# A change to a kernel

A Trainium2 kernel in raw Bass. Each change is traced through the code before it is run; then its result is given, and at the end why.

## The inputs

The reference program's inputs, by name, type and shape:

~~~text
x: float32 [4, 512, 256]
ctx_1024: float32 [4, 1024, 256]
mask_1x1xSxS2_ik0: int32 [1, 1, 512, 1024]
L0_attn_w_qkv: float32 [256, 3072]
L0_attn_w_o: float32 [1024, 256]
L0_attn_log_p: float32 [16, 1, 1]
L0_attn_log_a: float32 [16, 1, 1]
L0_attn_w1: float32 [32, 32]
L0_attn_b1: float32 [32]
L0_attn_w2: float32 [32, 16]
L0_attn_b2: float32 [16]
L0_xattn_Wq: float32 [256, 256]
L0_xattn_Wk: float32 [256, 256]
L0_xattn_Wv: float32 [256, 256]
L0_xattn_Wo: float32 [256, 256]
L0_xattn_bo: float32 [256]
L0_ffn_Wq: float32 [256, 512]
L0_ffn_Wk: float32 [256, 512]
L0_ffn_Ws: float32 [256, 40]
L0_ffn_Wd: float32 [256, 40]
L0_ffn_Wv: float32 [5, 256, 64]
L0_ffn_Wo: float32 [5, 64, 256]
L1_attn_W_qkv: float32 [768, 256]
L1_attn_W_o: float32 [256, 256]
L1_xattn_w_q: float32 [256, 256]
L1_xattn_b_q: float32 [256]
L1_xattn_w_k: float32 [256, 256]
L1_xattn_b_k: float32 [256]
L1_xattn_w_v: float32 [256, 256]
L1_xattn_b_v: float32 [256]
L1_xattn_w_o: float32 [256, 256]
L1_xattn_b_o: float32 [256]
L1_ffn_gate_w: float32 [32, 256]
L1_ffn_gate_bias: float32 [32]
L1_ffn_w_gate: float32 [32, 128, 256]
L1_ffn_w_up: float32 [32, 128, 256]
L1_ffn_w_down: float32 [32, 256, 128]
L1_ffn_sh_gate: float32 [256, 256]
L1_ffn_sh_up: float32 [256, 256]
L1_ffn_sh_down: float32 [256, 256]
~~~

## The kernel

This version passes the check below. Parts that the changes do not touch are left out, as marked.

~~~python
import numpy as np
import concourse.bass as bass
from concourse import mybir
from contextlib import ExitStack
F32 = mybir.dt.float32
BF16 = mybir.dt.bfloat16
I32 = mybir.dt.int32
ALU = mybir.AluOpType
ACT = mybir.ActivationFunctionType
AX = mybir.AxisListType
P = 128
B, S, DM = 4, 512, 256
NI = S // P
KD = DM // P
CTX = 1024
BANK = 512
NEG = -1e30
MASKED = -float(2 ** 30)
STAGES = "ABCDEF"
def rope_half_tables():
    d = 64
    inv = (1.0 / 10000.0 ** (np.arange(0, d, 2, dtype=np.float32) / np.float32(d))).astype(np.float32)
    ang = np.outer(np.arange(S, dtype=np.float32), inv).astype(np.float32)
    ang = np.concatenate([ang, ang], -1).T
    cos, sin = np.cos(ang.astype(np.float64)), np.sin(ang.astype(np.float64))
    sin[: d // 2] = -sin[: d // 2]
    return np.tile(cos, (2, 1)).astype(np.float32), np.tile(sin, (2, 1)).astype(np.float32)
def rope_pair_tables():
    d = 16
    inv = (np.float32(10000.0) ** (np.arange(0, d, 2, dtype=np.float32) / np.float32(d))).astype(np.float32)
    ang = (np.arange(S, dtype=np.float32)[:, None] / inv[None, :]).astype(np.float32)
    ang = np.repeat(ang, 2, axis=1).T
    cos, sin = np.cos(ang.astype(np.float64)), np.sin(ang.astype(np.float64))
    sin[0::2] = -sin[0::2]
    return np.tile(cos, (8, 1)).astype(np.float32), np.tile(sin, (8, 1)).astype(np.float32)
class Chain:
    def __init__(self, eng, sem):
        self.eng, self.sem, self.n = eng, sem, 0
    def link(self, ins):
        self.n += 1
        ins.then_inc(self.sem, 1)
        self.eng.wait_ge(self.sem, self.n)
class Steps:
    def __init__(self, eng, bars, clears):
        self.eng, self.bars, self.clears, self.k = eng, bars, clears, 0
    def end(self):
        k = self.k % 3
        self.k += 1
        self.eng.drain().then_inc(self.bars[k], 1)
        self.eng.wait_ge(self.bars[k], 5)
        if self.clears:
            self.eng.sem_clear(self.bars[(k - 1) % 3])
    def end_round(self, sems=()):
        self.end()
        if self.clears:
            for s in sems:
                self.eng.sem_clear(s)
        self.end()
        while self.k % 3:
            self.end()
class Attn16:
    def __init__(self, name, nk, causal, masked, rope, cross):
        self.name, self.nk, self.causal, self.masked, self.rope, self.cross = name, nk, causal, masked, rope, cross
        self.nj = nk // P
        self.halves = nk // BANK
        if cross:
            self.tiles = [("k", t, f) for t in range(2) for f in range(self.halves)] + [("q", 0, 0), ("q", 1, 0)]
            self.moves = [("out", "k", 0), ("in", "k", 0), ("out", "k", 1), ("out", "q", 0), ("in", "q", 0), ("in", "k", 1),
                          ("out", "q", 1), ("in", "q", 1)]
        else:
            self.tiles = [(kind, t, 0) for t in range(2) for kind in "kq"]
            self.moves = [(way, kind, t) for t in range(2) for way in ("out", "in") for kind in "kq"]
        self.step = 2 if rope else 1
        self.banks_deep = 4 if cross else 6 // self.step
        if causal:
            self.s_tiles = [(i, 0, (i + 1) * P) for i in range(NI)]
            self.units = [[j] for j in range(self.nj)]
        else:
            self.s_tiles = [(i, f * BANK, BANK) for i in range(NI) for f in range(self.halves)]
            self.units = [[2 * u, 2 * u + 1] for u in range(self.nj // 2)]
    def bank(self, e):
        return 2 + e % 4 if self.cross else self.step * e % 6
NH = 16
HD = 16
NE, NSH = 32, 2
WARM_LN, WARM_T, WARM_STACK = 22, 6, 22
NRING = 6
CB = Attn16("B", CTX, False, False, False, True)
CD = Attn16("D", S, True, False, True, False)
CE = Attn16("E", CTX, False, True, False, True)
CFG = {"B": CB, "D": CD, "E": CE}
QPART = [0, 0, 1, 0, 1, 2]
KPART = [0, 1, 0, 2, 1, 0]
KR = 6 * HD
KST = KR + 3
Y_BANKS = [0, 1, 4, 5]
def decoder(nc, io, out, rounds=B):
    ctx = ExitStack()
    with ctx:
        def sb(name, shape, dt=F32):
            return ctx.enter_context(nc.sbuf_tensor(name, shape, dt))
        def sem(name):
            s = ctx.enter_context(nc.semaphore(name))
            counting.append(s)
            return s
# ... lines 106 to 111 left out
        identb = sb("identb", [P, P], BF16)
        caus = sb("caus", [P, P], BF16)
# ... lines 114 to 136 left out
        NWIN = 528
# ... lines 138 to 143 left out
        WCOLS = 3712
        wbuf = sb("wbuf", [P, 2, WCOLS])
        ps = ctx.enter_context(nc.psum_tensor("ps", [P, 8, BANK], F32))
        bars = [ctx.enter_context(nc.semaphore(f"phase{k}")) for k in range(3)]
        setup_loaded = ctx.enter_context(nc.semaphore("setup_loaded"))
        setup_dve = ctx.enter_context(nc.semaphore("setup_dve"))
        setup_pool_sem = ctx.enter_context(nc.semaphore("setup_pool"))
        setup_pe_sem = ctx.enter_context(nc.semaphore("setup_pe"))
        setup_act = ctx.enter_context(nc.semaphore("setup_act"))
        ctx_loaded = sem("ctx_loaded")
        x_stored = sem("x_stored")
        dve_chain = sem("dve_chain")
        pool_chain = sem("pool_chain")
        ln_var = sem("ln_var")
        ln_pow = sem("ln_pow")
        ln_xn = sem("ln_xn")
        ln_tr = sem("ln_tr")
        ln_T = sem("ln_T")
        w_loaded = {s: sem(f"w_loaded_{s}") for s in "BCDE"}
        sm = {}
        for c in CFG:
            if c in STAGES:
                for n in ("proj", "val", "split", "v_mm", "v_up", "v_zero", "part_out", "stack_in0", "stack_in1", "s_mm", "s_max",
                          "m_parts", "m_mm", "m_row", "st_mm", "exp", "pv", "o_up", "den_mm", "den_up", "recip", "o_norm", "y_mm"):
                    sm[c, n] = sm["B", n] if c == "D" and "B" in STAGES else sem(f"{n}_{c}")
        def scope(fn):
            with ExitStack() as inner:
                return fn(lambda name, shape, dt=F32: inner.enter_context(nc.sbuf_tensor(name, shape, dt)))
        NVAL = 4
        def attn16_mem(sb2):
            m = {}
            m["QS"] = sb2("QS", [P, NH, S], BF16)
            m["KS"] = sb2("KS", [P, NH, CTX], BF16)
            m["VP"] = sb2("VP", [P, CTX // P, NH, 32])
            m["val"] = sb2("val", [P, NVAL, BANK])
# ... lines 179 to 192 left out
        qd = nc.dram_tensor("qparts", (3, 2, P, S), BF16, kind="Internal").ap()
        kd = nc.dram_tensor("kparts", (3, 2, P, CTX), BF16, kind="Internal").ap()
        WIDTH = {"B": 2560, "D": 3584, "E": 2560, "C": 3616}
        ORDER = [s for s in "BCDE" if s in STAGES]
        slot_of = {s: n % 2 for n, s in enumerate(ORDER)}
        def W(stage, first, cols):
            return wbuf[:, slot_of[stage], first:first + cols]
        def ln_dve(dve, ch, n):
# ... lines 201 to 212 left out
            for i in range(NI):
                nc.vector.tensor_scalar(xn[:, i, :], x[:, i, :], mv[:, i, 0:1], rstd[:, i:i + 1],
                                        ALU.subtract, ALU.mult).then_inc(ln_xn, 1)
        def ln_pool(pool, n):
            pool.wait_ge(ln_var, n + 1)
            nc.gpsimd.tensor_tensor(rstd[:, :], mv[:, :, 1], half[:, :], ALU.pow).then_inc(ln_pow, 1)
        def keep_warm(count, bank=7):
            for _ in range(count):
                nc.tensor.matmul(ps[:, bank, :], identb[:, :], mneg[:, 0, 0:BANK], start=True, stop=True)
        def ln_pe(pe, n):
            for i in range(NI):
                pe.wait_ge(ln_xn, NI * n + i + 1)
                for k in range(KD):
                    last = nc.tensor.transpose(ps[:, k, i * P:(i + 1) * P], xn[:, i, k * P:(k + 1) * P], ident[:, :])
            last.then_inc(ln_tr, 1)
        def ln_act(act, n):
            act.wait_ge(ln_tr, n + 1)
            for k in range(KD):
                last = nc.scalar.activation(xnT[:, k, :], ps[:, k, :], ACT.Copy)
            last.then_inc(ln_T, 1)
        def a16_sp(sp, c):
# ... lines 234 to 236 left out
            for way, kind, t in c.moves:
                dram, parts, stack = (qd, m["QP"], m["QS"]) if kind == "q" else (kd, m["KP"], m["KS"])
                n = S if kind == "q" else c.nk
                if way == "out":
                    last = max(e for e, tile in enumerate(c.tiles) if tile[:2] == (kind, t))
                    sp.wait_ge(g("split"), last + 1)
                    outs += 1
                    sp.dma_start(dram[:, t, :, 0:n].rearrange("a p n -> p a n"), parts[:, :, t, 0:n]).then_inc(g("part_out"), 16)
                    continue
                sp.wait_ge(g("part_out"), 16 * outs)
                for r in range(6):
                    src = dram[(QPART if kind == "q" else KPART)[r], t, :, 0:n].rearrange("(e d) n -> d e n", d=HD)
                    sp.dma_start(stack[HD * r:HD * r + HD, 8 * t:8 * t + 8, 0:n], src).then_inc(g(f"stack_in{t}"), 16)
        def a16_pool(pool, ch, c):
            m = M16
            ch.link(nc.gpsimd.memset(m["VP"][:, :, :, :], 0.0))
            ch.link(nc.gpsimd.memset(m["VP"][:, :, :, HD:HD + 1], 1.0))
            nc.gpsimd.memset(m["KS"][KR:KST, :, 0:c.nk], 1.0).then_inc(sm[c.name, "v_zero"], 1)
            for q in range(3):
                pool.wait_ge(sm[c.name, "recip"], NI * (q + 1))
                nc.gpsimd.tensor_tensor(m["ON"][:, q, :], m["OT"][:, q, :], m["rec"][:, :], ALU.mult).then_inc(sm[c.name, "o_norm"], 1)
        def a16_pe(pe, c, n):
            m = M16
            g = lambda s: sm[c.name, s]
            src = ctxT if c.cross else xnT
            nw = 4 if c.rope else 2
            wq, wk = 0, (2 if c.rope else 1) * KD * DM
            wv = nw * KD * DM
            wo = wv + KD * DM
            pe.wait_ge(w_loaded[c.name], 16)
            if c.cross:
                pe.wait_ge(ctx_loaded, 16)
            def project(e):
                kind, t, f = c.tiles[e]
                if e >= c.banks_deep:
                    pe.wait_ge(g("val"), e - c.banks_deep + 1)
                for v in range(c.step):
                    base = (wq if kind == "q" else wk) + v * KD * DM
                    for k in range(KD):
                        rhs = xnT[:, k, :] if kind == "q" else src[:, k, f * BANK:(f + 1) * BANK]
                        last = nc.tensor.matmul(ps[:, c.bank(e) + v, :], W(c.name, base + k * DM + t * P, P), rhs,
                                                start=(k == 0), stop=(k == KD - 1))
                last.then_inc(g("proj"), 1)
            def values(j):
                if j >= 2:
                    pe.wait_ge(g("v_up"), j - 1)
                for e in range(2):
                    jt = 2 * j + e
                    o = ps[:, 6 + j % 2, e * DM:(e + 1) * DM]
                    for k in range(KD):
                        last = nc.tensor.matmul(o, src[:, k, jt * P:(jt + 1) * P],
                                                W(c.name, wv + k * DM, DM), start=(k == 0), stop=(k == KD - 1 and not c.masked))
                    if c.masked:
                        last = nc.tensor.matmul(o, ones[:, :], bvE[0:1, :], start=False, stop=True)
                last.then_inc(g("v_mm"), 1)
            if c.cross:
                for e in range(4):
# ... lines 294 to 298 left out
                    project(e)
            else:
                keep_warm(WARM_LN)
                ln_pe(pe, n)
                keep_warm(WARM_T)
                pe.wait_ge(ln_T, n + 1)
                for e in range(4):
                    project(e)
                values(0)
            for j in range(1, c.nj // 2):
                values(j)
            pe.wait_ge(g("v_up"), c.nj // 2)
            pe.wait_ge(g("v_zero"), 1)
            pe.wait_ge(g("val"), len(c.tiles))
            keep_warm(WARM_STACK)
            ns, nu = len(c.s_tiles), len(c.units)
            def scores(h, tiles):
                if h % 8 == 0 and 0 in tiles:
                    pe.wait_ge(g(f"stack_in{h // 8}"), 12 * 16)
                for e in tiles:
                    s = h * ns + e
                    i, f, w = c.s_tiles[e]
                    if s >= 2:
                        pe.wait_ge(g("s_max"), s - 1)
                    o = ps[:, s % 2, 0:w]
                    plain = not (c.causal or c.masked)
                    last = nc.tensor.matmul(o, m["QS"][0:KR, h, i * P:(i + 1) * P], m["KS"][0:KR, h, f:f + w],
                                            start=True, stop=plain)
                    if c.causal:
                        last = nc.tensor.matmul(ps[:, s % 2, i * P:(i + 1) * P], identb[:, :], caus[:, :], start=False, stop=True)
                    if c.masked:
                        last = nc.tensor.matmul(o, identb[:, :], mneg[:, i, f:f + w], start=False, stop=True)
                    last.then_inc(g("s_mm"), 1)
            def max_row(h):
                pe.wait_ge(g("m_parts"), h + 1)
                if h:
                    pe.wait_ge(g("m_row"), h)
                if h >= 6 and h % 4 == 2:
                    pe.wait_ge(g("den_up"), (h - 2) // 4)
                for i in range(NI):
                    last = nc.tensor.matmul(ps[KR:KST, 7, i * P:(i + 1) * P], m["nmp"][:, h % 2, i, :], identb[:, :],
                                            start=True, stop=True)
                last.then_inc(g("m_mm"), 1)
            def scores_t(h, u):
                gu = h * nu + u
                if u == 0:
                    pe.wait_ge(g("m_row"), h + 1)
                if gu >= 2:
                    pe.wait_ge(g("exp"), gu - 1)
                for e, j in enumerate(c.units[u]):
                    q0 = j * P if c.causal else 0
                    o = ps[:, 2 + 2 * (gu % 2) + e, 0:S - q0]
                    plain = not (c.causal or c.masked)
                    last = nc.tensor.matmul(o, m["KS"][0:KST, h, j * P:(j + 1) * P], m["QS"][0:KST, h, q0:S],
                                            start=True, stop=plain)
                    if c.causal:
                        last = nc.tensor.matmul(o[:, 0:P], identb[:, :], causT[:, :], start=False, stop=True)
                    if c.masked:
                        last = nc.tensor.matmul(o, identb[:, :], mnegT[:, j, :], start=False, stop=True)
                last.then_inc(g("st_mm"), 1)
            def weighted(h, u):
                gu = h * nu + u
                pe.wait_ge(g("exp"), gu + 1)
                if h % 4 == 0 and u == 0 and h:
                    pe.wait_ge(g("o_up"), h // 4)
                for e, j in enumerate(c.units[u]):
                    q0 = j * P if c.causal else 0
                    r = 32 * (h % 4)
                    last = nc.tensor.matmul(ps[r:r + 32, 6, q0:S], m["VP"][:, j, h, :], m["PT"][:, gu % 2, e, 0:S - q0],
                                            start=(j == 0), stop=(j == c.nj - 1), tile_position=(0, r))
                last.then_inc(g("pv"), 1)
            def denominators(q):
                pe.wait_ge(g("o_up"), q + 1)
                nc.tensor.matmul(ps[:, 7, :], selden[:, :], m["OT"][:, q, :], start=True, stop=True).then_inc(g("den_mm"), 1)
            scores(0, range(ns))
            scores(1, range(ns))
# ... lines 375 to 396 left out
            for i in range(NI):
                pe.wait_ge(g("o_norm"), 3 + i + 1)
                nc.tensor.matmul(ps[:, Y_BANKS[i], 0:DM], m["ON"][:, 3, i * P:(i + 1) * P],
                                 W(c.name, wo + 3 * DM, DM), start=False, stop=True).then_inc(g("y_mm"), 1)
        def a16_act(act, c, n):
            m = M16
            g = lambda s: sm[c.name, s]
            def val(e):
                kind, t, f = c.tiles[e]
                act.wait_ge(g("proj"), e + 1)
                if e >= NVAL:
                    act.wait_ge(g("split"), e - NVAL + 1)
                o = m["val"][:, e % NVAL, :]
                if c.masked:
                    nc.scalar.activation(o, ps[:, c.bank(e), :], ACT.Identity, bias=(bqE if kind == "q" else bkE)[:, t:t + 1]).then_inc(g("val"), 1)
                else:
                    nc.scalar.activation(o, ps[:, c.bank(e), :], ACT.Copy).then_inc(g("val"), 1)
            def values(j):
                act.wait_ge(g("v_mm"), j + 1)
                nc.scalar.activation(m["VP"][:, 2 * j:2 * j + 2, :, 0:HD],
                                     ps[:, 6 + j % 2, :].rearrange("p (j h d) -> p j h d", j=2, d=HD), ACT.Copy).then_inc(g("v_up"), 1)
            if c.cross:
                for e in range(4):
                    val(e)
            ln_act(act, n)
            act.wait_ge(g("v_zero"), 1)
            values(0)
            if c.cross:
# ... lines 425 to 429 left out
            def row(h):
                act.wait_ge(g("m_mm"), h + 1)
                nc.scalar.activation(m["QS"][KR:KST, h, :], ps[KR:KST, 7, :], ACT.Copy).then_inc(g("m_row"), 1)
            def denominators(q):
                act.wait_ge(g("den_mm"), q + 1)
                if q:
                    act.wait_ge(g("recip"), NI * q)
                nc.scalar.activation(m["den"][:, :], ps[:, 7, :], ACT.Copy).then_inc(g("den_up"), 1)
            row(0)
            for h in range(NH):
                for u in range(nu):
                    gu = h * nu + u
                    act.wait_ge(g("st_mm"), gu + 1)
                    if gu >= 2:
                        act.wait_ge(g("pv"), gu - 1)
                    n = len(c.units[u])
                    w = S - c.units[u][0] * P if c.causal else S
                    b0 = 2 + 2 * (gu % 2)
                    nc.scalar.activation(m["PT"][:, gu % 2, 0:n, 0:w], ps[:, b0:b0 + n, 0:w], ACT.Exp,
                                         scale=HD ** -0.5).then_inc(g("exp"), 1)
                    if u == 0 and h >= 5 and h % 4 == 1:
                        denominators(h // 4 - 1)
# ... lines 452 to 454 left out
        def a16_dve(dve, ch, c):
            m = M16
            g = lambda s: sm[c.name, s]
            def parts(dst, src, rest, last_sem):
                ch.link(nc.vector.tensor_copy(dst(0), src))
                ch.link(nc.vector.tensor_tensor(rest, src, dst(0), ALU.subtract))
                ch.link(nc.vector.tensor_copy(dst(1), rest))
                nc.vector.tensor_tensor(dst(2), rest, dst(1), ALU.subtract).then_inc(last_sem, 1)
            for e, (kind, t, f) in enumerate(c.tiles):
                if c.rope:
                    dve.wait_ge(g("proj"), e + 1)
                    b0 = c.bank(e)
                    if e >= 1:
                        dve.wait_ge(g("split"), e)
                    ch.link(nc.vector.tensor_tensor(m["rope"][:, :], ps[:, b0 + 1, :], sinD[:, :], ALU.mult))
                    ch.link(nc.vector.tensor_tensor(m["val"][:, e % NVAL, :], ps[:, b0, :], cosD[:, :], ALU.mult))
                    nc.vector.tensor_tensor(m["val"][:, e % NVAL, :], m["val"][:, e % NVAL, :], m["rope"][:, :], ALU.add).then_inc(g("val"), 1)
                dve.wait_ge(g("val"), e + 1)
                if c.masked and kind == "q":
                    ch.link(nc.vector.tensor_tensor(m["val"][:, e % NVAL, :], m["val"][:, e % NVAL, :], live[:, :], ALU.mult))
                if e >= 1:
                    dve.wait_ge(g("split"), e)
                dst = (lambda a: m["QP"][:, a, t, :]) if kind == "q" else (lambda a: m["KP"][:, a, t, f * BANK:(f + 1) * BANK])
                parts(dst, m["val"][:, e % NVAL, :], m["rest"][:, :], g("split"))
            ns, nu = len(c.s_tiles), len(c.units)
            def recip(q, i):
                if i == 0:
                    dve.wait_ge(g("den_up"), q + 1)
                    if q:
                        dve.wait_ge(g("o_norm"), q)
                t = slice(i * P, (i + 1) * P)
                nc.vector.reciprocal(m["rec"][:, t], m["den"][:, t]).then_inc(g("recip"), 1)
            def maxima(h, q=None):
                for e, (i, f, w) in enumerate(c.s_tiles):
                    s = h * ns + e
                    dve.wait_ge(g("s_mm"), s + 1)
                    nc.vector.tensor_reduce(m["mx"][:, h % 2, i, f // BANK:f // BANK + 1], ps[:, s % 2, 0:w], AX.X, ALU.max).then_inc(g("s_max"), 1)
                    if q is not None and e < NI:
                        recip(q, e)
                dve.wait_ge(g("s_max"), (h + 1) * ns)
                if c.halves == 2:
                    ch.link(nc.vector.tensor_tensor(m["nm"][:, :], m["mx"][:, h % 2, :, 0], m["mx"][:, h % 2, :, 1], ALU.max))
                    ch.link(nc.vector.tensor_scalar(m["nm"][:, :], m["nm"][:, :], -1.0, None, ALU.mult))
                else:
                    ch.link(nc.vector.tensor_scalar(m["nm"][:, :], m["mx"][:, h % 2, :, 0], -1.0, None, ALU.mult))
                if h >= 2:
                    dve.wait_ge(g("m_mm"), h - 1)
                parts(lambda a: m["nmp"][:, h % 2, :, a], m["nm"][:, :], m["nr"][:, :], g("m_parts"))
                dve.wait_ge(g("m_parts"), h + 1)
# ... lines 504 to 526 left out
        EXTRA = {}
        SETUP_MORE = {}
        def named(prefix, *names):
            if prefix in STAGES:
                for n in names:
                    sm[prefix, n] = sem(f"{n}_{prefix}")
        def spread(ap, axis, shape):
            return ap.unsqueeze(axis).broadcast_to(shape)
        def top_mask(ch, v, groups, n, keep, c1, c2, mask):
            shape = [P, groups, n, n]
            other, own = spread(v, 2, shape), spread(v, 3, shape)
            earlier = spread(tri[:, 0:n, 0:n], 1, shape)
            ch.link(nc.vector.tensor_tensor(c1, other, own, ALU.is_gt))
            ch.link(nc.vector.tensor_tensor(c2, other, own, ALU.is_equal))
            ch.link(nc.vector.tensor_tensor(c2, c2, earlier, ALU.mult))
            ch.link(nc.vector.tensor_tensor(c1, c1, c2, ALU.add))
            ch.link(nc.vector.tensor_reduce(mask, c1, AX.X, ALU.add))
            ch.link(nc.vector.tensor_scalar(mask, mask, keep - 0.5, None, ALU.is_lt))
        CH, CW, CN = 8, 64, 5
# ... lines 546 to 568 left out
        MC = scope(c_mem)
        C_Q, C_K, C_G, C_X, C_O = 0, 1024, 2048, 2208, 2848
        KT_AE = [P, P, CN * CW - 2 * P]
        def c_pe(pe, _, n, st):
# ... lines 573 to 597 left out
            def scores(s):
                h, i = divmod(s, NI)
                if s >= 2:
                    pe.wait_ge(g("exp"), s - 1)
                r = CW * (h % 2)
                nc.tensor.matmul(ps[:, s % 2, :], m["qk"][r:r + CW, h // 2, i * P:(i + 1) * P], m["qk"][r:r + CW, 4 + h // 2, :],
                                 start=True, stop=True).then_inc(g("s_mm"), 1)
            def turn(s):
                pe.wait_ge(g("exp"), s + 1)
                if s >= 2:
                    pe.wait_ge(g("pt_up"), s - 1)
                for j in range(NI):
                    last = nc.tensor.transpose(ps[:, 2 + s % 2, j * P:(j + 1) * P], m["Pr"][:, s % 2, j * P:(j + 1) * P], ident[:, :])
                last.then_inc(g("tr"), 1)
            def weighted(h):
                pe.wait_ge(g("pt_up"), NI * (h + 1))
                pe.wait_ge(g("v_up"), NI)
                if h % 2 == 0 and h >= 4:
                    pe.wait_ge(g("o_up"), h // 2 - 1)
                r = CW * (h % 2)
                for j in range(NI):
                    last = nc.tensor.matmul(ps[r:r + CW, 4 + (h // 2) % 2, :], m["V"][:, j, h * CW:(h + 1) * CW], m["PT"][:, h % 2, j, :],
                                            start=(j == 0), stop=(j == NI - 1), tile_position=(0, r))
                last.then_inc(g("pv"), 1)
            def back(q):
                pe.wait_ge(g("o_up"), q + 1)
                if q >= 2:
                    pe.wait_ge(g("attn"), q - 1)
                for i in range(NI):
                    last = nc.tensor.transpose(ps[:, 6 + q % 2, i * P:(i + 1) * P], m["OT"][:, q % 2, i * P:(i + 1) * P], ident[:, :])
                last.then_inc(g("ob_mm"), 1)
# ... lines 629 to 668 left out
            def up(s):
                h, i = divmod(s, NI)
                act.wait_ge(g("tr"), s + 1)
                if h >= 2:
                    act.wait_ge(g("pv"), h - 1)
                nc.scalar.activation(m["PT"][:, h % 2, :, i * P:(i + 1) * P],
                                     ps[:, 2 + s % 2, :].rearrange("p (j q) -> p j q", j=NI), ACT.Copy).then_inc(g("pt_up"), 1)
# ... lines 676 to 690 left out
        POOL_MIX = 2
        DVE_E = 3
        def mix(eng, ch, i):
            m = MC
            k = 1 if eng is nc.gpsimd else 0
            shape = [P, CH, CW]
            dst = m["V"][:, i, :].rearrange("p (h k) -> p h k", h=CH)
            for e in range(CN):
                gate = spread(m["sg"][:, i, 0:CH * CN].rearrange("p (h e) -> p h e", e=CN)[:, :, e], 2, shape)
                val = spread(m["xv"][:, i, e * CW:(e + 1) * CW], 1, shape)
                o = dst if e == 0 else m["tmp"][:, k, :].rearrange("p (h k) -> p h k", h=CH)
                ch.link(eng.tensor_tensor(o, val, gate, ALU.mult))
                if e:
                    add = eng.tensor_tensor(dst, dst, o, ALU.add)
                    if e < CN - 1:
                        ch.link(add)
            add.then_inc(sm["C", "v_up"], 1)
        def add_pair(eng, ch, q, experts, done, n=0):
            m = MC
# ... lines 710 to 713 left out
                ch.link(eng.tensor_tensor(t, m["at"][:, :, :].rearrange("p i (h k) -> p i h k", h=2), pick, ALU.mult))
# ... lines 715 to 720 left out
            return n
        def c_pool(pool, ch, n, st):
            g = lambda s: sm["C", s]
            pool.wait_ge(g("gated"), 1)
            pool.wait_ge(g("xv_up"), NI)
            for i in range(NI - POOL_MIX, NI):
                mix(nc.gpsimd, ch, i)
            added = 0
            for q in range(CH // 2):
                pool.wait_ge(g("attn"), q + 1)
                added = add_pair(nc.gpsimd, ch, q, range(CN) if q < CH // 2 - 1 else range(DVE_E, CN), g("ae_pool"), added)
        def c_dve(dve, ch, n, st):
# ... lines 733 to 744 left out
            def maximum(s):
                dve.wait_ge(g("s_mm"), s + 1)
                ch.link(nc.vector.tensor_reduce(m["nm"][:, s:s + 1], ps[:, s % 2, :], AX.X, ALU.max))
                nc.vector.tensor_scalar(m["nm"][:, s:s + 1], m["nm"][:, s:s + 1], -(CW ** -0.5), None, ALU.mult).then_inc(g("negm"), 1)
            def pair(q):
                dve.wait_ge(g("pv"), 2 * q + 2)
                if q >= 2:
                    dve.wait_ge(g("ob_mm"), q - 1)
                nc.vector.tensor_copy(m["OT"][:, q % 2, :], ps[:, 4 + q % 2, :]).then_inc(g("o_up"), 1)
                ch.link(nc.vector.reciprocal(m["rden"][:, :, 2 * q:2 * q + 2], m["den"][:, :, 2 * q:2 * q + 2]))
                dve.wait_ge(g("ob_mm"), q + 1)
                if q:
                    dve.wait_ge(g("ae_pool"), CN * q)
                for i in range(NI):
                    last = nc.vector.tensor_tensor(m["at"][:, i, :].rearrange("p (h k) -> p h k", h=2),
                                                   ps[:, 6 + q % 2, i * P:(i + 1) * P].rearrange("p (h k) -> p h k", h=2),
                                                   spread(m["rden"][:, i, 2 * q:2 * q + 2], 2, [P, 2, CW]), ALU.mult)
                last.then_inc(g("attn"), 1)
            dve.wait_ge(g("xv_up"), NI)
            for s in range(CH * NI):
                h, i = divmod(s, NI)
                maximum(s)
                if s < NI - POOL_MIX:
                    mix(nc.vector, ch, s)
                if i == 3 and h >= 2 and h % 2 == 0:
                    pair(h // 2 - 1)
            pair(CH // 2 - 1)
            dve.wait_ge(g("attn"), CH // 2)
            add_pair(nc.vector, ch, CH // 2 - 1, range(DVE_E), g("ae_dve"))
            for i in range(NI):
                dve.wait_ge(g("y_mm"), i + 1)
                ch.link(nc.vector.tensor_tensor(x[:, i, :], x[:, i, :], ps[:, 4 + i, 0:DM], ALU.add))
        EXTRA["C"] = dict(pe=c_pe, act=c_act, dve=c_dve, pool=c_pool, sp=lambda *a: None)
        named("F", "lg_mm", "lg_exp", "comb", "ct_mm", "ct_up", "gu_mm", "silu", "gu", "down")
        if "F" in STAGES:
            w_in = [sem(f"w_in{k}_F") for k in range(NRING)]
# ... lines 781 to 801 left out
        MF = scope(f_mem)
        ahead = sem("ahead")
        def load_ahead(sp, b, signal):
            sp.dma_start(M1["x"][:, :, :], io["x"][bass.ds(b, 1), :, :].rearrange("o (t p) d -> p (o t) d", p=P)).then_inc(signal, 16)
            sp.dma_start(M1["w"][:, :, :], io["wA"].rearrange("(k p) c -> p k c", p=P)).then_inc(signal, 16)
            sp.dma_start(M1["wo"][:, :, :], io["woA"].rearrange("(k p) c -> p k c", p=P)).then_inc(signal, 16)
        def f_sp(sp, b, *_):
            for e in range(NE + NSH):
                if e >= NRING:
                    sp.wait_ge(sm["F", "down"], e - NRING + 1)
                sp.dma_start(MF["w"][:, e % NRING, :], io["wF"][e]).then_inc(w_in[e % NRING], 16)
                if e == NRING - 1:
                    load_ahead(sp, b + 1, ahead)
            sp.wait_ge(ahead, 3 * 16)
        def f_pe(pe, _, n, st):
# ... lines 817 to 824 left out
            def up(e):
                pe.wait_ge(w_in[e % NRING], 16 * (e // NRING + 1))
                if e >= 2:
                    pe.wait_ge(g("gu"), e - 1)
                for v in range(2):
                    for k in range(KD):
# ... lines 831 to 842 left out
            def down(e):
                pe.wait_ge(g("gu"), e + 1)
                for i in range(NI):
                    last = nc.tensor.matmul(ps[:, 6 + i // 2, (i % 2) * DM:(i % 2 + 1) * DM], m["gu"][:, e % 2, i * P:(i + 1) * P],
                                            m["w"][:, e % NRING, 2 * DM:3 * DM], start=(e == 0 and i % 2 == 0),
                                            stop=(e == NE + NSH - 1), skip_group_check=True)
                last.then_inc(g("down"), 1)
# ... lines 850 to 854 left out
        def f_act(act, _, n, st):
# ... lines 856 to 859 left out
            for e in range(NE + NSH):
# ... lines 861 to 864 left out
                if e >= 2:
                    act.wait_ge(g("gu"), e - 1)
                nc.scalar.activation(m["si"][:, e % 2, :], ps[:, e % 2, :], ACT.Silu).then_inc(g("silu"), 1)
        def f_dve(dve, ch, n, st):
# ... lines 869 to 902 left out
            for e in range(NE + NSH):
# ... lines 904 to 906 left out
                if e < NSH:
                    nc.vector.tensor_tensor(m["gu"][:, e % 2, :], m["si"][:, e % 2, :], ps[:, 2 + e % 2, :], ALU.mult).then_inc(g("gu"), 1)
                else:
                    ch.link(nc.vector.tensor_tensor(m["tm"][:, :], m["si"][:, e % 2, :], ps[:, 2 + e % 2, :], ALU.mult))
                    nc.vector.tensor_tensor(m["gu"][:, e % 2, :], m["tm"][:, :], ps[:, 4 + e % 2, :], ALU.mult).then_inc(g("gu"), 1)
                    dve.wait_ge(g("gu"), e + 1)
            dve.wait_ge(g("down"), NE + NSH)
            for i in range(NI):
                ch.link(nc.vector.tensor_tensor(x[:, i, :], x[:, i, :], ps[:, 6 + i // 2, (i % 2) * DM:(i % 2 + 1) * DM], ALU.add))
        EXTRA["F"] = dict(pe=f_pe, act=f_act, dve=f_dve, pool=lambda *a: None, sp=f_sp)
        AH, AW = 16, 64
        SA_R = [4, 2, 1, 1]
        CH_R = [4, 4, 4, 4]
        CHUNKS = [(i, r) for i in range(NI) for r in range(0, 16, CH_R[i])]
        NCHUNK = len(CHUNKS)
        CH_MAX = max(CH_R[i] * (i + 1) * P for i in range(NI))
        HB = [0, 1, 6]
        BACK = 399
        sk = [nc.dram_tensor(f"scores_kerple{i}", (2 * AH, P, (i + 1) * P), F32, kind="Internal").ap() for i in range(NI)]
        named("A", "rot", "qk_mm", "qk_up", "e_mm", "e_up", "out0", "out1", "out2", "out3", "cmb0", "cmb1", "fin0", "fin1", "fin2", "fin3",
              "w1", "gelu", "w2", "mixed", "negm", "exp", "prob", "tr", "pt_up", "pv", "ot_up", "y_mm", "y_up")
        KT_A = AH * AW // P
        AC = 3 * AH * AW
        TRI_L = [(i + 1) * P for i in range(NI)]
        def a1_mem(sb2):
            m = dict(both)
            m["qk"] = sb2("a_qk", [P, 16, S])
            m["rot"] = sb2("a_rot", [P, 2, S])
            m["w"] = sb2("a_w", [P, KD, AC])
            m["x"] = sb2("a_x", [P, NI, DM])
            sb2("a_apart", [P, CH_MAX * 3 // 2])
            m["Ss"] = sb2("a_Ss", [P, 4 * sum(TRI_L)])
            return m
        def a2_mem(sb2):
            m = dict(both)
            m["PT"] = sb2("a_PT", [P, NI, 16, P])
            m["cmb"] = sb2("a_cmb", [P, 2, 2, CH_MAX])
            m["fin"] = sb2("a_fin", [P, 4, CH_MAX])
            hid2 = sb2("a_hid", [P, BANK])
            m["hid"] = [xn[:, 0:2, :].rearrange("p a c -> p (a c)"), xn[:, 2:4, :].rearrange("p a c -> p (a c)"), hid2[:, :]]
            m["OT"] = spare[:, KT_A * DM:KT_A * (DM + P)].rearrange("p (t c) -> p t c", t=KT_A)
            m["nm"] = sb2("a_nm", [P, 4, 16])
            m["den"] = sb2("a_den", [P, 4, 16])
            return m
        def a_mem(sb2):
            both.update(V=sb2("a_V", [P, NI, AH * AW]), wo=spare[:, 0:KT_A * DM].rearrange("p (t c) -> p t c", t=KT_A))
            return scope(a1_mem), scope(a2_mem)
        spare = wbuf[:, 1, :]
        both = {}
        M1, M2 = scope(a_mem)
        def chunk(n):
            i, r = CHUNKS[n]
            return i, r, CH_R[i], (i + 1) * P
        A_UNITS = [(n, f, q) for n, (i, _) in enumerate(CHUNKS) for q in range(0, CH_R[i], SA_R[i]) for f in range(2)]
        A_TURNS = [[(q, j) for q in range(0, CH_R[i], 4) for j in range(i + 1)] for i, _ in CHUNKS]
        UNITS_TO = [sum(u[0] < n for u in A_UNITS) for n in range(NCHUNK + 1)]
        TURNS_TO = [sum(len(t) for t in A_TURNS[:n]) for n in range(NCHUNK + 1)]
        ROWS_TO = [sum(CH_R[i] for i, _ in CHUNKS[:n]) for n in range(NCHUNK + 1)]
        TILE_END = [max(n for n in range(NCHUNK) if CHUNKS[n][0] == i) for i in range(NI)]
        kt_ready = ctx.enter_context(nc.semaphore("kt_ready"))
        kt_act = ctx.enter_context(nc.semaphore("kt_act"))
        kt_dve = ctx.enter_context(nc.semaphore("kt_dve"))
        kt_out = ctx.enter_context(nc.semaphore("kt_out"))
        first_loaded = ctx.enter_context(nc.semaphore("first_loaded"))
        def a_sp(sp, _, n, st):
            g = lambda s: sm["A", s]
            def load(c):
                i, r, R, L = chunk(c)
                rows = sk[i].rearrange("r (f g q) j -> g r f (q j)", f=2, g=4)
                part = slice(r * L, (r + R) * L)
                for u in range(4):
                    sp.dma_start(M2["cmb"][32 * u:32 * u + 32, c % 2,
                                 :, 0:R * L], rows[u, :, :, part]).then_inc(g(f"cmb{c % 2}"), 16)
                if c >= 4:
                    sp.wait_ge(g("tr"), TURNS_TO[c - 3])
                rows = sk[i][0:AH].rearrange("h (g q) j -> g h (q j)", g=8)
                sp.dma_start(M2["fin"][:, c % 4, 0:R * L], rows[:, :, part]).then_inc(g(f"fin{c % 4}"), 16)
            for grp in range(16):
                hq, i = divmod(grp, NI)
                L = (i + 1) * P
# ... lines 987 to 1001 left out
        def a_pe(pe, _, n, st):
# ... lines 1003 to 1005 left out
            HW = AH * AW
# ... lines 1007 to 1036 left out
            def up(k):
                c, f, q = A_UNITS[k]
                i, _, _, L = chunk(c)
                if k == UNITS_TO[c]:
                    pe.wait_ge(g(f"cmb{c % 2}"), 16 * 4 * (c // 2 + 1))
                if k >= 3:
                    pe.wait_ge(g("gelu"), k - 2)
                R = SA_R[i]
                nc.tensor.matmul(ps[:, HB[k % 3], 0:R * L], w1A[:, :], m["cmb"][:, c % 2, f, q * L:(q + R) * L],
                                 start=True, stop=True).then_inc(g("w1"), 1)
            def down(k):
                c, f, q = A_UNITS[k]
                i, _, _, L = chunk(c)
                w = k // 2
                pe.wait_ge(g("gelu"), k + 1)
                if w >= 2:
                    pe.wait_ge(g("mixed"), w - 1)
                nc.tensor.matmul(ps[64 * f:64 * f + 64, 2 + w % 2, 0:SA_R[i] * L], w2A[:, :], m["hid"][k % 3][:, 0:SA_R[i] * L],
                                 start=True, stop=True, tile_position=(0, 64 * f)).then_inc(g("w2"), 1)
# ... lines 1056 to 1069 left out
            def weighted(i):
                pe.wait_ge(g("pt_up"), TURNS_TO[TILE_END[i] + 1])
                for h in range(AH):
                    r, t = AW * (h % 2), h // 2
                    for j in range(i + 1):
                        rhs = m["PT"][:, j, :, :].rearrange("p q (g h) -> p h g q", h=AH)[:, h]
                        o = ps[r:r + AW, 4 + t // 4, (t % 4) * P:(t % 4 + 1) * P].rearrange("p (g q) -> p g q", g=8)
                        last = nc.tensor.matmul(o, m["V"][:, j, h * AW:(h + 1) * AW], rhs, start=(j == 0), stop=(j == i), tile_position=(0, r))
                last.then_inc(g("pv"), 1)
            def project(i):
                pe.wait_ge(g("ot_up"), i + 1)
                if i:
                    pe.wait_ge(g("y_up"), i)
                for t in range(KT_A):
                    last = nc.tensor.matmul(ps[:, 7, 0:DM], m["OT"][:, t, :], m["wo"][:, t, :], start=(t == 0), stop=(t == KT_A - 1))
                last.then_inc(g("y_mm"), 1)
# ... lines 1086 to 1104 left out
        def a_act(act, _, n, st):
# ... lines 1106 to 1131 left out
            for s in range(NCHUNK + 1):
# ... lines 1133 to 1140 left out
                if s:
                    c = s - 1
                    _, _, R, L = chunk(c)
# ... lines 1144 to 1148 left out
        def a_dve(dve, ch, n, st):
# ... lines 1150 to 1160 left out
            def turned(c, first, end=None):
                r = chunk(c)[1]
                for k in range(len(A_TURNS[c]))[first:end]:
                    t = TURNS_TO[c] + k
                    q, j = A_TURNS[c][k]
                    dve.wait_ge(g("tr"), t + 1)
                    nc.vector.tensor_copy(m["PT"][:, j, r + q:r + q + 4, :],
                                          ps[:, 4 + t % 2, :].rearrange("p (q c) -> p q c", q=4)).then_inc(g("pt_up"), 1)
            for s in range(NCHUNK + 3):
                if s < NCHUNK:
                    i, r, CR, L = chunk(s)
                    R = SA_R[i]
# ... lines 1173 to 1195 left out
                if 1 <= s <= NCHUNK:
                    c = s - 1
                    slot = c % 4
                    _, _, CR, L = chunk(c)
# ... lines 1200 to 1219 left out
        def ker_mem(sb2):
            m = dict(above=sb2("k_above", [P, 20500]))
            for t in ("lp", "la", "b2", "e", "r"):
                m[t] = sb2("k_" + t, [P, 2])
            m["dist"] = sb2("k_dist", [P, NWIN])
            m["ahead"] = sb2("k_ahead", [P, NWIN])
            m["kt"] = sb2("k_kt", [P, NWIN])
            return m
        MK = scope(ker_mem)
        N_SETUP = 21
        def more_sp(sp):
            sp.dma_start(gateW[:, :, :], io["gateW"].rearrange("(k p) e -> p k e", p=P)).then_inc(setup_loaded, 16)
            sp.dma_start(gateB[:, :], io["gateB"].partition_broadcast(P)).then_inc(setup_loaded, 16)
            for t, n in ((w1A, "w1A"), (w2A, "w2A"), (b1A, "b1A"), (cosA, "cosA"), (sinA, "sinA"), (MK["lp"][:, 0:1], "lp"),
                         (MK["lp"][:, 1:2], "la"), (MK["b2"][:, 0:1], "b2"), (MK["dist"], "dist"), (MK["ahead"], "ahead")):
                sp.dma_start(t if len(n) == 2 else t[:, :], io[n]).then_inc(setup_loaded, 16)
        def kerple_out(sp):
            sp.wait_ge(kt_ready, 1)
            for i in range(NI):
                L = (i + 1) * P
                rows = sk[i][AH:2 * AH].rearrange("h (g q) j -> g h q j", g=8)
                for q in range(16):
                    t0 = BACK - i * P - q
                    sp.dma_start(rows[:, :, q, :], MK["kt"][:, t0:t0 + L]).then_inc(kt_out, 16)
# ... lines 1244 to 1246 left out
            def link(ins):
                n[0] += 1
                ins.then_inc(kt_dve, 1)
                dve.wait_ge(kt_dve, n[0])
# ... lines 1251 to 1261 left out
        def more_act(act):
            m = MK
            act.wait_ge(kt_dve, 2)
            nc.scalar.activation(m["la"][:, :], m["e"][:, :], ACT.Exp).then_inc(kt_act, 1)
            act.wait_ge(kt_act, 1)
            nc.scalar.activation(m["la"][:, :], m["la"][:, :], ACT.Ln, bias=1.0).then_inc(kt_act, 1)
            act.wait_ge(kt_dve, 4)
            nc.scalar.activation(m["kt"][:, :], m["dist"][:, :], ACT.Ln, bias=1.0, scale=m["r"][:, 1:2]).then_inc(kt_act, 1)
        def more_pool(pool):
            nc.gpsimd.memset(tri[:, :, :], 1.0).then_inc(setup_pool_sem, 1)
            nc.gpsimd.memset(selE[:, :, :], 0.0).then_inc(setup_pool_sem, 1)
            pool.wait_ge(setup_pool_sem, 10)
            nc.gpsimd.affine_select(out=tri[:, :, :], in_=tri[:, :, :], compare_op=ALU.is_ge, fill=0.0,
                                    base=-1, pattern=[[1, 8], [-1, 8]], channel_multiplier=0).then_inc(setup_pool_sem, 1)
            for a in range(3):
                nc.gpsimd.affine_select(out=selE[:, :, :], in_=selE[:, :, :], compare_op=ALU.not_equal, fill=1.0,
                                        base=-NE * a, pattern=[[-1, NE], [0, P]], channel_multiplier=1).then_inc(setup_pool_sem, 1)
                pool.wait_ge(setup_pool_sem, 12 + a)
        SETUP_MORE.update(sp=more_sp, pool=more_pool, dve=more_dve, act=more_act)
        def setup_mem(sb2):
            return dict(mi=sb2("mi", [P, NI, CTX], I32), mt=sb2("mt", [P, CTX // P, S], I32), dg=sb2("dg", [P, S]),
                        ones=sb2("ones", [P, P]), cf=sb2("cf", [P, 2, P]), mm=sb2("mm", [P, NI]))
        SU = scope(setup_mem)
        def setup_sp(sp):
            sp.dma_start(SU["mi"][:, :, :], io["mask"].rearrange("(i p) j -> p i j", p=P)).then_inc(setup_loaded, 16)
            sp.dma_start(SU["mt"][:, :, :], io["maskT"].rearrange("(j p) i -> p j i", p=P)).then_inc(setup_loaded, 16)
            for t, n in ((cosD, "cosD"), (sinD, "sinD"), (bqE, "bqE"), (bkE, "bkE")):
                sp.dma_start(t[:, :], io[n]).then_inc(setup_loaded, 16)
            for t, n in ((boB, "boB"), (bvE, "bvE"), (boE, "boE")):
                sp.dma_start(t[:, :], io[n].partition_broadcast(P)).then_inc(setup_loaded, 16)
            SETUP_MORE["sp"](sp)
# ... lines 1293 to 1329 left out
        def setup_pe(pe):
            pe.wait_ge(setup_dve, 4 + NI)
            nc.tensor.matmul(ps[:, 0, :], SU["ones"][:, :], SU["dg"][:, :], start=True, stop=True).then_inc(setup_pe_sem, 1)
        def setup_scalar(act):
            act.wait_ge(setup_pe_sem, 1)
            nc.scalar.activation(live[:, :], ps[:, 0, :], ACT.Copy).then_inc(setup_act, 1)
            SETUP_MORE["act"](act)
        block = ctx.enter_context(nc.Block())
        SETUP_PHASES = 3
        def load_weights(sp, s):
            sp.dma_start(W(s, 0, WIDTH[s]), io["w" + s]).then_inc(w_loaded[s], 16)
        @block.sync
        def _(sp):
# ... lines 1343 to 1350 left out
            with sp.Fori(0, rounds) as b:
                if ORDER:
                    load_weights(sp, ORDER[0])
                sp.dma_start(ctxT[:, :, :], io["ctxT"][bass.ds(b, 1), :, :].rearrange("o (k p) j -> p (o k) j", p=P)).then_inc(ctx_loaded, 16)
                for n, s in enumerate(STAGES):
                    if s in ORDER and ORDER.index(s) + 1 < len(ORDER):
# ... lines 1357 to 1369 left out
        @block.gpsimd
        def _(pool):
            st = Steps(pool, bars, False)
            setup_pool(pool)
# ... lines 1374 to 1434 left out
def lay_out_more(d, a, ktiles):
# ... lines 1436 to 1445 left out
    def feature_rows(w):
        return w.transpose(0, 2, 1).reshape(-1, KD, P, P).transpose(0, 2, 1, 3).reshape(-1, P, DM)
# ... lines 1448 to 1456 left out
    d["b1A"] = np.tile(a["L0_attn_b1"], 4).reshape(P, 1)
    d["lp"], d["la"], d["b2"] = (np.tile(a["L0_attn_" + n].reshape(-1), 8).reshape(P, 1) for n in ("log_p", "log_a", "b2"))
# ... lines 1459 to 1464 left out
    def ktiles(w):
        k = w.shape[0] // P
        return w.reshape(k, P, w.shape[1]).transpose(1, 0, 2).reshape(P, -1)
    def padded_out(w):
        q = np.zeros((NH, 32, w.shape[1]), w.dtype)
        q[:, :HD, :] = w.reshape(NH, HD, -1)
        return ktiles(q.reshape(NH * 32, -1))
# ... lines 1472 to 1488 left out
    lay_out_more(d, a, ktiles)
    return {n: np.ascontiguousarray(v) for n, v in d.items()}
def kernel(**inputs):
    import concourse.bacc as _bacc
    from concourse import mybir as _mybir
    from concourse.bass_utils import run_bass_kernel_spmd as _run
    nc = _bacc.Bacc("TRN2", target_bir_lowering=False, num_devices=1)
    arrays, io = {}, {}
    for name, a in lay_out(inputs).items():
        arrays[f"in_{name}"] = a
        io[name] = nc.dram_tensor(f"in_{name}", a.shape, _mybir.dt.from_np(a.dtype), kind="ExternalInput").ap()
    out = nc.dram_tensor("out_0", (B, S, DM), _mybir.dt.float32, kind="ExternalOutput").ap()
    decoder(nc, io, out, B)
    r = _run(nc, [arrays], core_ids=[0])
    return r.results[0]["out_0"]
~~~

## The check

Each version is built for the chip and then run in the instruction-level simulator with its race detector on. The run must end, and the outputs must be finite and agree with the reference within bounds. A version can fail by a data race, a semaphore race, a deadlock, NaN or inf, wrong values, a read of memory that it has not written, or a refusal by the build. The simulator fills memory that was never written with NaN and refuses most reads of bytes that still belong to an earlier tile.

## Change 1, to the kernel above

~~~diff
--- before.py
+++ after.py
@@ -71,6 +71,7 @@
             self.tiles = [(kind, t, 0) for t in range(2) for kind in "kq"]
             self.moves = [(way, kind, t) for t in range(2) for way in ("out", "in") for kind in "kq"]
         self.step = 2 if rope else 1
+        self.s_banks = [0, 1]
         self.banks_deep = 4 if cross else 6 // self.step
         if causal:
             self.s_tiles = [(i, 0, (i + 1) * P) for i in range(NI)]
@@ -163,7 +164,7 @@
         sm = {}
         for c in CFG:
             if c in STAGES:
-                for n in ("proj", "val", "split", "v_mm", "v_up", "v_zero", "part_out", "stack_in0", "stack_in1", "s_mm", "s_max",
+                for n in ("proj", "val", "split", "v_mm", "v_up", "v_zero", "k_ones", "part_out", "stack_in0", "stack_in1", "s_mm", "s_max",
                           "m_parts", "m_mm", "m_row", "st_mm", "exp", "pv", "o_up", "den_mm", "den_up", "recip", "o_norm", "y_mm"):
                     sm[c, n] = sm["B", n] if c == "D" and "B" in STAGES else sem(f"{n}_{c}")
         def scope(fn):
@@ -250,8 +251,10 @@
         def a16_pool(pool, ch, c):
             m = M16
             ch.link(nc.gpsimd.memset(m["VP"][:, :, :, :], 0.0))
-            ch.link(nc.gpsimd.memset(m["VP"][:, :, :, HD:HD + 1], 1.0))
-            nc.gpsimd.memset(m["KS"][KR:KST, :, 0:c.nk], 1.0).then_inc(sm[c.name, "v_zero"], 1)
+            nc.gpsimd.memset(m["VP"][:, :, :, HD:HD + 1], 1.0).then_inc(sm[c.name, "v_zero"], 1)
+            pool.wait_ge(sm[c.name, "v_zero"], 1)
+            nc.gpsimd.memset(m["KS"][KR:KST, :, 0:c.nk], 1.0).then_inc(sm[c.name, "k_ones"], 1)
+            pool.wait_ge(sm[c.name, "k_ones"], 1)
             for q in range(3):
                 pool.wait_ge(sm[c.name, "recip"], NI * (q + 1))
                 nc.gpsimd.tensor_tensor(m["ON"][:, q, :], m["OT"][:, q, :], m["rec"][:, :], ALU.mult).then_inc(sm[c.name, "o_norm"], 1)
@@ -308,7 +311,6 @@
             for j in range(1, c.nj // 2):
                 values(j)
             pe.wait_ge(g("v_up"), c.nj // 2)
-            pe.wait_ge(g("v_zero"), 1)
             pe.wait_ge(g("val"), len(c.tiles))
             keep_warm(WARM_STACK)
             ns, nu = len(c.s_tiles), len(c.units)
@@ -318,14 +320,16 @@
                 for e in tiles:
                     s = h * ns + e
                     i, f, w = c.s_tiles[e]
-                    if s >= 2:
-                        pe.wait_ge(g("s_max"), s - 1)
-                    o = ps[:, s % 2, 0:w]
+                    n = len(c.s_banks)
+                    if s >= n:
+                        pe.wait_ge(g("s_max"), s - n + 1)
+                    bank = c.s_banks[s % n]
+                    o = ps[:, bank, 0:w]
                     plain = not (c.causal or c.masked)
                     last = nc.tensor.matmul(o, m["QS"][0:KR, h, i * P:(i + 1) * P], m["KS"][0:KR, h, f:f + w],
                                             start=True, stop=plain)
                     if c.causal:
-                        last = nc.tensor.matmul(ps[:, s % 2, i * P:(i + 1) * P], identb[:, :], caus[:, :], start=False, stop=True)
+                        last = nc.tensor.matmul(ps[:, bank, i * P:(i + 1) * P], identb[:, :], caus[:, :], start=False, stop=True)
                     if c.masked:
                         last = nc.tensor.matmul(o, identb[:, :], mneg[:, i, f:f + w], start=False, stop=True)
                     last.then_inc(g("s_mm"), 1)
@@ -341,6 +345,8 @@
                 last.then_inc(g("m_mm"), 1)
             def scores_t(h, u):
                 gu = h * nu + u
+                if gu == 0:
+                    pe.wait_ge(g("k_ones"), 1)
                 if u == 0:
                     pe.wait_ge(g("m_row"), h + 1)
                 if gu >= 2:
@@ -488,7 +494,7 @@
                 for e, (i, f, w) in enumerate(c.s_tiles):
                     s = h * ns + e
                     dve.wait_ge(g("s_mm"), s + 1)
-                    nc.vector.tensor_reduce(m["mx"][:, h % 2, i, f // BANK:f // BANK + 1], ps[:, s % 2, 0:w], AX.X, ALU.max).then_inc(g("s_max"), 1)
+                    nc.vector.tensor_reduce(m["mx"][:, h % 2, i, f // BANK:f // BANK + 1], ps[:, c.s_banks[s % len(c.s_banks)], 0:w], AX.X, ALU.max).then_inc(g("s_max"), 1)
                     if q is not None and e < NI:
                         recip(q, e)
                 dve.wait_ge(g("s_max"), (h + 1) * ns)
@@ -761,11 +767,11 @@
                                                    spread(m["rden"][:, i, 2 * q:2 * q + 2], 2, [P, 2, CW]), ALU.mult)
                 last.then_inc(g("attn"), 1)
             dve.wait_ge(g("xv_up"), NI)
+            for i in range(NI - POOL_MIX):
+                mix(nc.vector, ch, i)
             for s in range(CH * NI):
                 h, i = divmod(s, NI)
                 maximum(s)
-                if s < NI - POOL_MIX:
-                    mix(nc.vector, ch, s)
                 if i == 3 and h >= 2 and h % 2 == 0:
                     pair(h // 2 - 1)
             pair(CH // 2 - 1)
~~~

### Trace

1. The diff, hunk by hunk.
 - Attn16 gains `self.s_banks = [0, 1]`.
 - The name tuple gains "k_ones", giving semaphores k_ones_B (shared with D) and k_ones_E.
 - `a16_pool`: the VP ones memset now increments v_zero, Pool waits for it, the KS[96:99] memset increments k_ones, and Pool waits for that.
 - `a16_pe`: `pe.wait_ge(g("v_zero"), 1)` is removed.
 - `scores`: bank and wait threshold come from `s_banks`, through a local `n`; PSUM banks 0 and 1, semaphores s_max and s_mm.
 - `scores_t`: a wait on k_ones at gu == 0.
 - `maxima`: the bank read comes from `s_banks`.
 - `c_dve`: mix(0) and mix(1) move ahead of maximum(0); buffers V, tmp, sg, xv; semaphore v_up.

2. `s_banks`. The line sits after both branches of `if cross`, so CB, CD and CE all own it. With length 2, trip s=0 uses bank 0 with no wait and s=1 uses bank 1 with no wait. Trip s=2 uses bank 0 and waits s_max >= 2-2+1 = 1. In B, ns = 8, so the last is s=127: bank 1, wait s_max >= 126. The old form gave s % 2 and s-1, which are equal for each of these. In D, ns = 4 and the last is s=63: bank 1, wait 62. The causal addition writes `ps[:, bank, i * P:(i + 1) * P]`, the same bank as `o`. The reader in `maxima` uses `c.s_banks[s % len(c.s_banks)]`, the same sequence. Writer and reader agree throughout.

3. Does the new `n` inside `scores` disturb `ln_pe(pe, n)` or the wait on `ln_T`? `n` is assigned within the nested function `scores`, hence local to it. It is set before its first use there, in the same trip. The outer n is untouched, and no unset local is read.

4. Pool sequence in `a16_pool`. The first VP memset is linked, so Pool waits until zeros have landed. The ones memset covers column HD = 16 and raises v_zero to 1, then Pool waits v_zero >= 1. The KS memset covers partitions 96 to 98 and raises k_ones to 1; Pool waits. Both waits follow their own producer on that queue, so neither can block. The Trainium skill's GPSIMD page says the increment fires once the writes of all eight cores have landed, so v_zero = 1 implies both VP memsets are complete.

5. ACT and VP. `act.wait_ge(g("v_zero"), 1)` precedes `values(0)`, which writes columns 0:HD of VP. Those columns were last written by the zero memset, finished before the ones memset was issued. The ACT copies are therefore ordered after the zeros. Previously v_zero also covered KS; ACT writes QS[96:99] in `row`, a different tensor, and nothing printed in ACT touches KS. Nothing is lost on that engine.

6. PE lost its v_zero wait. Can `weighted` read VP, whose 32 columns include ones at 16 and zeros at 17:31, too early? PE still executes `pe.wait_ge(g("v_up"), c.nj // 2)`: 4 in B and E, 2 in D. Every v_up increment is made by an ACT copy issued after ACT's v_zero wait. The order is Pool memsets, v_zero, ACT copy, v_up, PE, so the full VP row is complete before any weighted matmul. An ordered path replaces the direct one.

7. PE and KS. `scores` reads `m["KS"][0:KR, ...]`, partitions 0 to 95, which come from the stack DMAs: r=5 ends at 96. The memset's rows 96 to 98 are disjoint. `scores_t` reads `m["KS"][0:KST, ...]`, and it now waits k_ones >= 1 when gu == 0. For h=0, u=0 the wait comes before the matmul; for gu=1 onward, PE's own queue has already passed that wait, provided unit 0 of head 0 is called first. The calls lie in lines 375 to 396, left out. St_mm is consumed and exp raised in gu order by ACT, so the printed counts need gu=0 first.

8. k_ones across stages. B and D share one semaphore; D's wait for 1 needs zero at its start. The same is needed of v_zero, proj and every name of the tuple, and `sem()` appends k_ones to `counting`. The clearing call itself is left out, so whether it walks the whole set cannot be read. The printed construction places k_ones in `sm` and `counting` exactly like its neighbours. Two added hardware semaphores are few against the 256 on the core, of which some are reserved; the visible names come to roughly 120, with C's list hidden.

9. `c_dve`: mix before maxima. mix(0) and mix(1) now run right after `dve.wait_ge(g("xv_up"), NI)`. They read xv, ready by that wait, and sg. Formerly maximum(0), with its s_mm wait and chain link, came before mix(0). Could s_mm have guarded V or sg? Pool writes V tiles 2 and 3 after only `gated` and `xv_up`, with no s_mm, so the V tensor is free at that point. For sg, the DVE-side write or wait lies in lines 733 to 744, left out; whether it closes with a link cannot be read.

10. Back-to-back mix on DVE. mix(0) ends with an unlinked add reading tmp[:,0] and incrementing v_up. mix(1) at e=0 writes V[:,1], not tmp, and links. That link waits for a later instruction of a strict FIFO engine, before e=1 overwrites tmp[:,0]. After mix(1), maximum(0) writes nm column 0 and reads bank 0, unrelated to V. Each e of 1 to 3 links both mult and add; e=4 links the mult. The pattern matches the read and write needs.

11. Could the move deadlock? PE's scores 0 and 1 need no exp; s=2 needs exp 1, which needs negm from maximum(0). DVE reaches it after the two mixes, which wait only on dve_chain. xv_up was already waited for ahead of maximum(0). `weighted` needs v_up = 4: two from DVE, now earlier, and two from Pool. Only delay results. Thresholds of v_up are sums over both engines with one full-count wait, NI, so the order of increments does not matter.

12. Weighing. The score-bank rewrite is arithmetically identical. The riskiest new access is PE's read of KS rows 96 to 98, closed by `pe.wait_ge(g("k_ones"), 1)` at gu == 0; VP is closed through v_up. Residual doubt rests on unseen lines: the clearing of k_ones between B and D, and the guard of sg on DVE. The forecast is that the version passes.

Verdict before the run: it passes the check (chance of passing: 87 in 100).

### Result

The version passed the check.

## Why change 1 passed

A near version failed with a data race:

~~~text
RaceCondition: Serialization hazard (Pool instruction with Q7 core 6 writing SBUF partitions 96-111 then Pool instruction with Q7 core 0 writing SBUF partitions 96-111): the earlier instruction is Pool instruction #25 and engine Pool is only synchronized with Pool instructions through #24 when the current instruction issues; two Q7 cores both reading, or both writing, the same 16 SBUF partitions at the same time can corrupt data and hang the Pool engine (seen on trn2 hardware). Make the Pool engine wait for the earlier instruction's completion before it issues the current one.
Earlier instruction:
[cut]
~~~

From that version to this one:

~~~diff
--- before.py
+++ after.py
@@ -72,13 +72,12 @@
             self.moves = [(way, kind, t) for t in range(2) for way in ("out", "in") for kind in "kq"]
         self.step = 2 if rope else 1
+        self.s_banks = [0, 1]
         self.banks_deep = 4 if cross else 6 // self.step
         if causal:
             self.s_tiles = [(i, 0, (i + 1) * P) for i in range(NI)]
             self.units = [[j] for j in range(self.nj)]
-            self.s_banks = [0, 1, 3, 5]
         else:
             self.s_tiles = [(i, f * BANK, BANK) for i in range(NI) for f in range(self.halves)]
             self.units = [[2 * u, 2 * u + 1] for u in range(self.nj // 2)]
-            self.s_banks = [0, 1]
     def bank(self, e):
         return 2 + e % 4 if self.cross else self.step * e % 6
@@ -254,5 +253,7 @@
             ch.link(nc.gpsimd.memset(m["VP"][:, :, :, :], 0.0))
             nc.gpsimd.memset(m["VP"][:, :, :, HD:HD + 1], 1.0).then_inc(sm[c.name, "v_zero"], 1)
+            pool.wait_ge(sm[c.name, "v_zero"], 1)
             nc.gpsimd.memset(m["KS"][KR:KST, :, 0:c.nk], 1.0).then_inc(sm[c.name, "k_ones"], 1)
+            pool.wait_ge(sm[c.name, "k_ones"], 1)
             for q in range(3):
                 pool.wait_ge(sm[c.name, "recip"], NI * (q + 1))
@@ -1504,5 +1505,5 @@
         io[name] = nc.dram_tensor(f"in_{name}", a.shape, _mybir.dt.from_np(a.dtype), kind="ExternalInput").ap()
     out = nc.dram_tensor("out_0", (B, S, DM), _mybir.dt.float32, kind="ExternalOutput").ap()
-    decoder(nc, io, out, 2)
+    decoder(nc, io, out, B)
     r = _run(nc, [arrays], core_ids=[0])
     return r.results[0]["out_0"]
~~~

The change splits one linked sequence. The ones memset on `m["VP"][:, :, :, HD:HD + 1]` lost its `ch.link` and only increments v_zero. The next Pool instruction writes `m["KS"][KR:KST, :, 0:c.nk]`, which starts at partition KR = 96. Q7 cores are counted from the operand's start partition, so core 6 of the VP memset and core 0 of the KS memset both serve partitions 96-111, although the tensors differ.

The rule that decides is the message's: two cores must not write the same 16 partitions at once. The skill's GPSIMD page agrees that consecutive Pool instructions are no barrier between cores. `pool.wait_ge(sm[c.name, "v_zero"], 1)` between the memsets closes it; in the kernel before, `ch.link` around the ones memset did.

The near version lacks that wait. Its message names core 6, then core 0, both writing 96-111, and Pool synchronized only through #24. Likely #24 is the linked zero memset and #25 the ones memset.

The second wait, on k_ones, guards the opposite pair: KS memset, then the ON multiply from partition 0. The printed recip wait likely covers that too, since recip follows den_up, o_up, pv and the PE wait on k_ones. The near run does not test it.

The trace in hindsight. The forecast was right, but the danger that the near version exposes was never raised. Step 4 found both Pool waits and that v_zero = 1 means the VP memsets are complete. The trace used this only to order the ACT copies and the PE reads (steps 5 and 6) and did not compare the cores of neighbouring Pool instructions. Step 12 ranked PE's read of KS rows 96 to 98 as riskiest; that read is guarded, yet the near run failed at the Pool pair. Steps 7, 8 and 9 rested on left-out lines: the order of the `scores_t` calls, the clearing of k_ones between B and D, and the guard of sg. The pass settles all three for the simulator; a chip was not run.

To carry over. When a change removes or moves a wait between consecutive Pool instructions, count each operand's Q7 cores from its start partition and check that different cores do not meet on the same 16 partitions, even in unrelated tensors.
